# A change to a kernel

A Trainium2 kernel in raw Bass. Each change is traced through the code before it is run; then its result is given, and at the end why.

## The inputs

The reference program's inputs, by name, type and shape:

~~~text
x: float32 [8, 128, 512]
itok_B_3_7: int32 [8]
itok_Bx16_0_63: int32 [8, 16]
itok_B_207_1644: int32 [8]
L0_cond_weight: float32 [8, 512, 512]
L0_attn_wq: float32 [512, 512]
L0_attn_wk: float32 [512, 128]
L0_attn_wv: float32 [512, 128]
L0_attn_wo: float32 [512, 512]
L0_cond2_Wq: float32 [4096, 512]
L0_cond2_Wk: float32 [1024, 512]
L0_cond2_Wv: float32 [1024, 512]
L0_cond2_Wo: float32 [512, 4096]
L0_cond2_q_norm_w: float32 [128]
L0_cond2_k_norm_w: float32 [128]
L0_cond2_k_cache: float32 [64, 32, 8, 128]
L0_cond2_v_cache: float32 [64, 32, 8, 128]
L0_ffn_gate: float32 [8, 16]
L0_ffn_kernel: float32 [512, 512]
L0_ffn_bias: float32 [512]
L0_ffn_lora_A: float32 [16, 32, 512]
L0_ffn_lora_B: float32 [16, 512, 32]
L0_ffn_lora_A_shared: float32 [32, 512]
L0_ffn_lora_B_shared: float32 [512, 32]
~~~

## The kernel

This version passes the check below. Parts that the changes do not touch are left out, as marked.

~~~python
from contextlib import ExitStack
import numpy as np
import concourse.bass as bass
from concourse import mybir
F32 = mybir.dt.float32
R32 = mybir.dt.float32r
BF16 = mybir.dt.bfloat16
I32 = mybir.dt.int32
ALU = mybir.AluOpType
ACT = mybir.ActivationFunctionType
AX = mybir.AxisListType
P = 128
B = 8
D = 512
C = D // P
H1, KV1, HD1 = 32, 8, 16
R1 = H1 // KV1
QKV1 = (H1 + 2 * KV1) * HD1
SCALE1 = HD1 ** -0.5
STEPS = B * KV1
H2, KV2, HD2 = 32, 8, 128
R2 = H2 // KV2
PAGES, PAGE, PAGES_ROW = 64, 32, 16
CACHED = PAGE * PAGES_ROW
KEYS = CACHED + P
KC = KEYS // P
SCALE2 = 1.0 / float(np.sqrt(HD2))
EPS = 1e-6
QC = R2 * HD2
WC = QC + 2 * HD2
GROUPS = KV2 * B
HALF = HD2 // 2
N_LORA, RANK = 16, 32
GJ = 8
LFLAT = D * RANK // GJ
MASKED = -1e30
LOWEST = -3e38
MAGIC_ROUND = 12582912.0
TWO_PI_PARTS = (6.28125, 0.0019350051879882812, 3.019916050561733e-07)
PI_SAFE = 3.1415925
RSQRT_MAGIC = 0x5F3759DF
def build_program(nc, I, out):
    ctx = ExitStack()
    with ctx:
        def sb(name, shape, dt=F32, scope=ctx):
            return scope.enter_context(nc.sbuf_tensor(name, shape, dt))
        def sem(name):
            return ctx.enter_context(nc.semaphore(name))
        x1_dram = nc.dram_tensor("x1_dram", [B, P, D], F32, kind="Internal").ap()
        tabs_dram = nc.dram_tensor("tabs_dram", [B, P, 4 * HD2], F32, kind="Internal").ap()
        aeff_dram = nc.dram_tensor("aeff_dram", [GJ, B, LFLAT], F32, kind="Internal").ap()
        beff_dram = nc.dram_tensor("beff_dram", [GJ, B, LFLAT], F32, kind="Internal").ap()
        bank = [ctx.enter_context(nc.psum_tensor(f"bank{i}", [P, 512], F32)) for i in range(4, 8)]
        pair = [ctx.enter_context(nc.psum_tensor(f"pair{i}", [P, 2, 512], F32)) for i in range(2)]
        b0, b1, b2, b3 = (pair[0][:, 0, :], pair[0][:, 1, :], pair[1][:, 0, :], pair[1][:, 1, :])
        b4, b5, b6, b7 = (t[:, :] for t in bank)
        xT_h = sb("xT_h", [P, C, B * P], R32)
        xT_l = sb("xT_l", [P, C, B * P], R32)
        ident = sb("ident", [P, P])
# ... lines 60 to 67 left out
        lw_raw = s1("lw_raw", [P, C, D])
        lw_h, lw_l = s1("lw_h", [P, C, D], R32), s1("lw_l", [P, C, D], R32)
        wa_h, wa_l = s1("wa_h", [P, C, QKV1], R32), s1("wa_l", [P, C, QKV1], R32)
        wo_h, wo_l = s1("wo_h", [P, C, D], R32), s1("wo_l", [P, C, D], R32)
        xr = [s1(f"xr{k}", [P, C, P]) for k in range(2)]
# ... lines 73 to 78 left out
        causal = s1("causal", [P, P])
        ids = s1("ids", [1, B], I32)
        lens_i = s1("lens_i", [P, B], I32)
        pos = s1("pos", [P, B])
        tok_no = s1("tok_no", [P, 1])
        inv_freq = s1("inv_freq", [P, HALF])
        qw, kw = s1("qw", [P, HD2]), s1("kw", [P, HD2])
        gate_bd = s1("gate_bd", [P, GJ * B])
        acc_flat = acc2[:, :, :].rearrange("p b d -> p (b d)")
        AN = B * HALF
# ... lines 89 to 91 left out
        LH = LFLAT // 2
        la = kv[0][:, :, :].rearrange("p c n -> p (c n)")
        leff = kv[1][0:GJ * B, :, :].rearrange("p c n -> p (c n)")
        raw = ExitStack()
        w_raw, wo_raw = sb("w_raw", [P, C, QKV1], F32, raw), sb("wo_raw", [P, C, D], F32, raw)
        raw.close()
        qT = [s1(f"qT{k}", [P, H1 // 2, P], R32) for k in range(2)]
        kT = [s1(f"kT{k}", [P, KV1 // 2, P], R32) for k in range(2)]
# ... lines 100 to 156 left out
        def ev(name):
            if name not in sems:
                sems[name] = sem(name)
            return sems[name]
        counted = {}
        def after(eng, ins, name, n=1):
            counted[name] = counted.get(name, 0) + n
            ins.then_inc(ev(name), n)
            eng.wait_ge(ev(name), counted[name])
        def wait(eng, name, n):
            if n >= 1:
                eng.wait_ge(ev(name), n)
        def f32(ap):
            return ap.bitcast(F32)
        def split_mm(pe, o, pairs, part=0, parts=1):
            size = len(pairs) // parts
            for n in range(size * part, size * (part + 1)):
                ah, al, bh, bl = pairs[n]
                pe.matmul(o, ah, bh, start=(n == 0), stop=False)
                pe.matmul(o, ah, bl, start=False, stop=False)
                last = pe.matmul(o, al, bh, start=False, stop=(n == len(pairs) - 1))
            return last
        def st_constants(who, e):
            if who == "sp":
                e.dma_start(ids[:, :], I["lora_ids"]).then_inc(ev("ld_ids"), 16)
                e.dma_start(page_ids[:, :], I["page_ids"]).then_inc(ev("ld_pages"), 16)
                e.dma_start(lens_i[:, :], I["lens"].partition_broadcast(P)).then_inc(ev("ld_small"), 16)
                e.dma_start(inv_freq[:, :], I["inv_freq"].partition_broadcast(P)).then_inc(ev("ld_small"), 16)
                e.dma_start(qw[:, :], I["q_norm_w"].partition_broadcast(P)).then_inc(ev("ld_small"), 16)
                e.dma_start(kw[:, :], I["k_norm_w"].partition_broadcast(P)).then_inc(ev("ld_small"), 16)
            if who == "pool":
                after(e, e.memset(ident[:, :], 0.0), "po_setup")
                after(e, e.affine_select(out=ident[:, :], in_=ident[:, :], compare_op=ALU.not_equal,
                                         fill=1.0, base=0, pattern=[[-1, P]], channel_multiplier=1), "po_setup")
                e.tensor_copy(ident_r[:, :], ident[:, :]).then_inc(ev("po_ident"), 1)
                after(e, e.memset(causal[:, :], 0.0), "po_setup")
                e.affine_select(out=causal[:, :], in_=causal[:, :], compare_op=ALU.is_ge, fill=MASKED,
                                base=0, pattern=[[-1, P]], channel_multiplier=1).then_inc(ev("po_causal"), 1)
                e.iota(key_no, pattern=[[1, CACHED]], base=0, channel_multiplier=0,
                       allow_small_or_imprecise_dtypes=True).then_inc(ev("po_iota"), 1)
                e.iota(tok_no[:, :], pattern=[[0, 1]], base=0, channel_multiplier=1,
                       allow_small_or_imprecise_dtypes=True).then_inc(ev("po_iota"), 1)
                e.memset(gate_bd[:, :], 0.0).then_inc(ev("po_gate0"), 1)
                e.memset(key_mask[:, :, CACHED:], 0.0).then_inc(ev("po_mask0"), 1)
        def st_lora_eff(who, e, which):
            src, dst = ((I["lora_a"], aeff_dram), (I["lora_b"], beff_dram))[which // 2]
            half = which % 2
            if who == "sp":
                if which == 0:
                    wait(e, "po_gate0", 1)
                    for j in range(GJ):
                        e.dma_start(gate_bd[N_LORA * j:N_LORA * (j + 1), B * j:B * (j + 1)],
                                    I["gate_t"]).then_inc(ev("ld_gate"), 16)
                wait(e, "pe_leff", 2 * which)
                e.dma_start(la, src[:, LH * half:LH * (half + 1)]).then_inc(ev("ld_la"), 16)
                wait(e, "dv_leff", 2 * (which + 1))
                e.dma_start(dst.rearrange("j b n -> (j b) n")[:, LH * half:LH * (half + 1)], leff)\
                    .then_inc(ev("st_leff"), 16)
            if who == "pe":
                if which == 0:
                    wait(e, "ld_gate", 16 * GJ)
                wait(e, "ld_la", 16 * (which + 1))
                for k in range(2):
                    wait(e, "dv_leff", 2 * which + k - 1)
                    e.matmul((b4, b5)[k][0:GJ * B, :], gate_bd[:, :], la[:, 512 * k:512 * (k + 1)],
                             start=True, stop=True).then_inc(ev("pe_leff"), 1)
            if who == "dve":
                wait(e, "st_leff", 16 * which)
                for k in range(2):
                    wait(e, "pe_leff", 2 * which + k + 1)
                    e.tensor_copy(leff[:, 512 * k:512 * (k + 1)], (b4, b5)[k][0:GJ * B, :]).then_inc(ev("dv_leff"), 1)
        def st_masks(who, e):
            if who == "dve":
                link = lambda ins: after(e, ins, "dv_tab")
                wait(e, "ld_small", 64)
                wait(e, "po_iota", 2)
                link(e.tensor_copy(lens[:, :], lens_i[:, :]))
                link(e.tensor_scalar(out=pos[:, :], in0=lens[:, :], scalar1=tok_no[:, 0:1], scalar2=None, op0=ALU.add))
                wait(e, "po_mask0", 1)
                for b in range(B):
                    e.tensor_scalar(out=key_mask[:, b, 0:CACHED], in0=key_no, scalar1=lens[:, b:b + 1],
                                    scalar2=MASKED, op0=ALU.is_ge, op1=ALU.mult).then_inc(ev("dv_mask"), 1)
        def st_angles(who, e):
# ... lines 240 to 255 left out
        def st_table(who, e, n):
            w, t = ((qw, 0), (qw, 1), (kw, 0), (kw, 1))[n]
            if who == "dve":
# ... lines 259 to 267 left out
                wait(e, "st_tab", 16 * n)
                for half in range(2):
                    f = cos if t == 0 else (ang, sin)[half]
                    part = half if t == 0 else 1 - half
                    e.tensor_tensor(tab[:, :, HALF * half:HALF * (half + 1)], f,
                                    w[:, HALF * part:HALF * (part + 1)].unsqueeze(1).broadcast_to([P, B, HALF]),
                                    ALU.mult).then_inc(ev("dv_tabn"), 1)
            if who == "sp":
                wait(e, "dv_tabn", 2 * (n + 1))
                e.dma_start(tabs_dram[:, :, HD2 * n:HD2 * (n + 1)].rearrange("b p d -> p b d"),
                            tab).then_inc(ev("st_tab"), 16)
        def st_weights1(who, e, kind):
            raw, hi, lo = ((w_raw, wa_h, wa_l), (wo_raw, wo_h, wo_l))[kind]
            if who == "sp":
                e.dma_start(raw[:, :, :], I[("w_qkv1", "w_o1")[kind]]).then_inc(ev("ld_w1"), 16)
            if who == "dve":
                wait(e, "ld_w1", 32)
                after(e, e.tensor_copy(hi[:, :, :], raw[:, :, :]), "dv_w1h")
                e.tensor_tensor(lo[:, :, :], raw[:, :, :], f32(hi[:, :, :]), ALU.subtract).then_inc(ev("dv_w1"), 1)
        turn_bank = {"p0": b6, "p1": b7, "0": b0, "1": b1, "2": b2}
        bank_uses = {}
        def turn_place(key):
            if key[0] == "pt":
                return f"p{key[1] % 2}"
            return "0" if key[0] == "o" else "2" if key[0] == "tq" and key[2] in (1, 3) else "1"
        def turn(key):
            where = turn_place(key)
            order = bank_uses.setdefault(where, [])
            if key not in order:
                order.append(key)
            return where, order.index(key)
        def turn_claim(pe, key):
            where, n = turn(key)
            wait(pe, f"turn_free_{where}", n)
            return turn_bank[where]
        def filled(e, key):
            if key in bank_uses.get(turn_place(key), ()):
                where, n = turn(key)
                wait(e, f"turn_ready_{where}", n + 1)
        def emptied(e, key):
            if key in bank_uses.get(turn_place(key), ()):
                where, n = turn(key)
                wait(e, f"turn_free_{where}", n + 1)
        def turn_ready(ins, key):
            ins.then_inc(ev(f"turn_ready_{turn(key)[0]}"), 1)
        def turn_read(e, key):
            filled(e, key)
            return turn_bank[turn(key)[0]]
        def turn_done(ins, key):
            ins.then_inc(ev(f"turn_free_{turn(key)[0]}"), 1)
        def evac_split(who, e, key, dst_h, dst_l, name):
            if who == "act":
                t = turn_read(e, key)
                e.activation(dst_h, t, ACT.Copy).then_inc(ev(f"ac_{name}"), 1)
            if who == "dve":
                t = turn_read(e, key)
                counted[name] = counted.get(name, 0) + 1
                wait(e, f"ac_{name}", counted[name])
                ins = e.tensor_tensor(dst_l, t, f32(dst_h), ALU.subtract)
                turn_done(ins, key)
        def flat(ap):
            return ap.rearrange("p a b -> p (a b)")
        def st_load1(who, e, b):
            if who == "sp":
                if b == 0:
                    wait(e, "ld_ids", 16)
                    st_load1.regs = [e.alloc_register(f"lora_id{k}") for k in range(B)]
                    e.load(st_load1.regs, ids[0:1, :])
                wait(e, "po_lw", b)
                w = e.snap(st_load1.regs[b], min_val=0, max_val=7)
                e.dma_start(lw_raw[:, :, :], I["lora_w"][bass.ds(w, 1), :, :, :].rearrange("a p c n -> (a p) c n"))\
                    .then_inc(ev("ld_lw"), 16)
                wait(e, "po_x", b - 1)
                e.dma_start(xr[b % 2][:, :, :], I["x_t"][:, :, P * b:P * (b + 1)]).then_inc(ev(f"ld_xr{b % 2}"), 16)
        def st_loadx(who, e, b):
            if who == "sp":
                wait(e, "dv_x1", b - 1)
                e.dma_start(x_in[b % 2][:, :], I["x"][b, :, :]).then_inc(ev(f"ld_x{b % 2}"), 16)
        def st_split1(who, e, b):
            cols = slice(P * b, P * (b + 1))
            if who == "dve":
                wait(e, "ld_lw", 16 * (b + 1))
                wait(e, "pe_cond", b)
                e.tensor_copy(lw_h[:, :, :], lw_raw[:, :, :]).then_inc(ev("dv_lw"), 1)
                wait(e, f"ld_xr{b % 2}", 16 * (b // 2 + 1))
                e.tensor_copy(xT_h[:, :, cols], xr[b % 2][:, :, :]).then_inc(ev("dv_x"), 1)
            if who == "pool":
                wait(e, "dv_lw", b + 1)
                wait(e, "pe_cond", b)
                e.tensor_tensor(lw_l[:, :, :], lw_raw[:, :, :], f32(lw_h[:, :, :]), ALU.subtract).then_inc(ev("po_lw"), 1)
                wait(e, "dv_x", b + 1)
                e.tensor_tensor(xT_l[:, :, cols], xr[b % 2][:, :, :], f32(xT_h[:, :, cols]), ALU.subtract).then_inc(ev("po_x"), 1)
        def st_cond(who, e, b, part):
            cols = slice(P * b, P * (b + 1))
            if who == "pe":
                wait(e, "po_lw", b + 1)
                wait(e, "po_x", b + 1)
                wait(e, "dv_x1", b - 2)
                last = split_mm(e, b0, [(xT_h[:, c, cols], xT_l[:, c, cols], lw_h[:, c, :], lw_l[:, c, :])
                                        for c in range(C)], part, 2)
                if part == 1:
                    last.then_inc(ev("pe_cond"), 1)
            if who == "act" and part == 1:
                wait(e, "pe_cond", b + 1)
                filled(e, ("h", b - 1))
                e.activation(h_sb[:, :], b0, ACT.Copy).then_inc(ev("ac_h"), 1)
        def st_hT(who, e, b):
            if who == "pe":
                wait(e, "ac_h", b + 1)
                t = turn_claim(e, ("h", b))
                for c in range(C):
                    last = e.transpose(t[:, P * c:P * (c + 1)], h_sb[:, P * c:P * (c + 1)], ident[:, :])
                turn_ready(last, ("h", b))
            else:
                if who in ("act", "dve"):
                    wait(e, "pe_qkv", 2 * b)
                evac_split(who, e, ("h", b), flat(hT_h[:, :, :]), flat(hT_l[:, :, :]), "hT")
        def st_q1(who, e, b, part):
            q = b1.rearrange("p (h o d) -> p h o d", h=H1, o=1)
            if who == "pe":
                emptied(e, ("h", b))
                if b == 0:
# ... lines 390 to 399 left out
            if who == "dve" and part == 1:
                wait(e, "ac_qs", b + 1)
                e.tensor_tensor(qs[:, :, 2:4, :], q.broadcast_to([P, H1, 2, HD1]), f32(qs[:, :, 0:2, :]),
                                ALU.subtract).then_inc(ev("dv_qs"), 1)
        def st_kv1(who, e, b):
            k = b2[:, 0:KV1 * HD1].rearrange("p (h o d) -> p h o d", h=KV1, o=1)
# ... lines 406 to 416 left out
            if who == "dve":
                wait(e, "ac_vs", b + 1)
                wait(e, "ac_ks", b + 1)
                e.tensor_tensor(ks[:, :, 1::2, :], k.broadcast_to([P, KV1, 2, HD1]), f32(ks[:, :, 0::2, :]),
                                ALU.subtract).then_inc(ev("dv_ks"), 1)
                e.tensor_tensor(vs[b % 2][:, :, 1, :], v, f32(vs[b % 2][:, :, 0, :]), ALU.subtract).then_inc(ev("dv_vs"), 1)
        def st_tq(who, e, b, k):
            key = ("tq", b, k)
            src = flat(ks[:, :, :, :].rearrange("p h f d -> p h (f d)")) if k == 4 else \
                flat(qs[:, :, :, :].rearrange("p h f d -> p h (f d)"))[:, 512 * k:512 * (k + 1)]
            if who == "pe":
# ... lines 428 to 434 left out
                for j in range(4):
                    last = e.transpose(t[:, P * j:P * (j + 1)], src[:, P * j:P * (j + 1)], ident_r[:, :])
                turn_ready(last, key)
            if who == ("act", "dve")[k % 2]:
                dst = kT[b % 2][:, :, :] if k == 4 else qT[b % 2][:, 4 * k:4 * (k + 1), :]
                t = turn_read(e, key)
                wait(e, "pe_s1", 8 * (b - 1))
                if b == 0:
                    wait(e, "dv_w1", 2)
                ins = e.activation(flat(dst), t, ACT.Copy) if who == "act" else e.tensor_copy(flat(dst), t)
                turn_done(ins, key)
        def st_scores1(who, e, b, s):
            n = 8 * b + s
            half, pr = s % 2, s // 2
            rows = slice(64 * half, 64 * (half + 1))
            sc = (b4, b5)[n % 2]
            if who == "pe":
                if s == 0:
                    for k in range(5):
                        emptied(e, ("tq", b, k))
                if n == 0:
                    wait(e, "dv_leff", 8)
                wait(e, "dv_s1", 4 * (n - 1))
                for r in range(R1):
                    last = e.matmul(sc[:, P * r:P * (r + 1)], qT[b % 2][rows, 4 * pr + r, :],
                                    kT[b % 2][rows, pr, :], start=True, stop=True)
                last.then_inc(ev("pe_s1"), 1)
        def st_max1(who, e, b, s):
            n = 8 * b + s
            sc = (b4, b5)[n % 2]
            if who == "dve":
                wait(e, "pe_s1", n + 1)
                filled(e, ("pt", n - 2))
                if n == 0:
# ... lines 469 to 474 left out
        def st_exp1(who, e, b, s):
            n = 8 * b + s
            if who == "act":
                wait(e, "dv_s1", 4 * (n + 1))
                wait(e, "dv_inv1", b - 1)
                for r in range(R1):
                    e.activation(p1[n % 2][:, r, :], p1[n % 2][:, r, :], ACT.Exp, bias=nm1[n % 2][:, r:r + 1],
                                 scale=-1.0, accum_out=sum1[b % 2][:, R1 * s + r:R1 * s + r + 1])\
                        .then_inc(ev("ac_exp1"), 1)
        def st_pt1(who, e, b, s):
            n = 8 * b + s
            key = ("pt", n)
            if who == "pe":
                wait(e, "ac_exp1", 4 * (n + 1))
                t = turn_claim(e, key)
                for r in range(R1):
                    last = e.transpose(t[:, P * r:P * (r + 1)], p1[n % 2][:, r, :], ident[:, :])
                turn_ready(last, key)
        def st_pt1_evac(who, e, b, s):
            n = 8 * b + s
            key = ("pt", n)
            if who in ("act", "dve"):
                wait(e, "pe_pv1", n - 1)
                evac_split(who, e, key, flat(pt_h[n % 2][:, :, :]), flat(pt_l[n % 2][:, :, :]), "pt1")
        def st_pv1(who, e, b, s):
            n = 8 * b + s
            if who == "pe":
# ... lines 502 to 508 left out
                for r in range(R1):
                    o = (b3, b2)[s // 4][:, 2 * HD1 * (R1 * (s % 4) + r):][:, 0:2 * HD1]
                    v = vs[b % 2][:, s, :, :].rearrange("p a d -> p (a d)")
                    e.matmul(o, pt_h[n % 2][:, r, :], v, start=True, stop=False)
                    last = e.matmul(o, pt_l[n % 2][:, r, :], v, start=False, stop=True)
                last.then_inc(ev("pe_pv1"), 1)
        def st_osum(who, e, b, half):
            if who == "dve":
                wait(e, "pe_pv1", 8 * b + 4 * (half + 1))
                if half == 0:
                    wait(e, "dv_onorm", b)
                e.tensor_reduce(osum[:, 16 * half:16 * (half + 1), :],
                                (b3, b2)[half].rearrange("p (h a d) -> p h d a", h=16, a=2), AX.X, ALU.add)\
                    .then_inc(ev("dv_osum"), 1)
        def st_onorm(who, e, b):
            if who == "dve":
                wait(e, "ac_exp1", 32 * (b + 1))
                e.reciprocal(inv1[:, :], sum1[b % 2][:, :]).then_inc(ev("dv_inv1"), 1)
                wait(e, "dv_inv1", b + 1)
                wait(e, "dv_osum", 2 * (b + 1))
                filled(e, ("o", b - 1))
                e.tensor_tensor(o_sb[:, :].rearrange("p (h d) -> p h d", h=H1), osum[:, :, :],
                                inv1[:, :].unsqueeze(2).broadcast_to([P, H1, HD1]), ALU.mult)\
                    .then_inc(ev("dv_onorm"), 1)
        def st_oT(who, e, b):
            key = ("o", b)
            if who == "pe":
                wait(e, "dv_onorm", b + 1)
                wait(e, "ac_h", min(b + 3, B))
                t = turn_claim(e, key)
                for c in range(C):
                    last = e.transpose(t[:, P * c:P * (c + 1)], o_sb[:, P * c:P * (c + 1)], ident[:, :])
                turn_ready(last, key)
            else:
                if who in ("act", "dve"):
                    wait(e, "pe_wo1", b)
                evac_split(who, e, key, flat(oT_h[:, :, :]), flat(oT_l[:, :, :]), "oT")
        def st_wo1(who, e, b, part):
            if who == "pe":
                emptied(e, ("o", b))
                last = split_mm(e, b0, [(oT_h[:, c, :], oT_l[:, c, :], wo_h[:, c, :], wo_l[:, c, :])
                                        for c in range(C)], part, 2)
                if part == 1:
                    last.then_inc(ev("pe_wo1"), 1)
            if who == "dve" and part == 1:
# ... lines 554 to 556 left out
                wait(e, f"st_x1_{b % 2}", 16 * (b // 2))
                e.tensor_tensor(x1[b % 2][:, :], b0, x_in[b % 2][:, :], ALU.add).then_inc(ev("dv_x1"), 1)
            if who == "sp" and part == 1:
                wait(e, "dv_x1", b + 1)
                e.dma_start(x1_dram[b, :, :], x1[b % 2][:, :]).then_inc(ev(f"st_x1_{b % 2}"), 16)
        def st_x1T(who, e, b):
            key = ("x1", b)
            cols = slice(P * b, P * (b + 1))
            if who == "pe":
                wait(e, "dv_x1", b + 1)
# ... lines 567 to 570 left out
            elif who in ("act", "dve"):
                t = turn_read(e, key).rearrange("p (c t) -> p c t", c=C)
                if who == "act":
                    wait(e, "pe_cond", b + 1)
                    e.activation(xT_h[:, :, cols], t, ACT.Copy).then_inc(ev("ac_x1T"), 1)
                else:
                    wait(e, "ac_x1T", b + 1)
                    turn_done(e.tensor_tensor(xT_l[:, :, cols], t, f32(xT_h[:, :, cols]), ALU.subtract), key)
        def st_phase2(who, e):
            for order in bank_uses.values():
                emptied(e, order[-1])
            wait(e, "st_x1_0", 16 * (B // 2))
            wait(e, "st_x1_1", 16 * (B // 2))
        def st_load2(who, e, i):
            if who == "sp":
                g, b = divmod(i, B)
                if i == 0:
                    wait(e, "ld_pages", 16)
                    wait(e, "st_tab", 64)
                    wait(e, "st_leff", 64)
                    wait(e, "pe_qkv", 2 * B)
                    st_load2.regs = [e.alloc_register(f"page{k}") for k in range(PAGES_ROW)]
# ... lines 593 to 600 left out
                for k in range(PAGES_ROW):
                    page = e.snap(st_load2.regs[k], min_val=0, max_val=PAGES - 1)
                    j, c = k % (P // PAGE), k // (P // PAGE)
                    e.dma_start(kv[i % 2][PAGE * j:PAGE * (j + 1), c, :],
                                I["kv_cache"][g, bass.ds(page, 1), :, :].rearrange("a p n -> (a p) n"))\
                        .then_inc(ev(f"ld_kv{i % 2}"), 16)
        def st_wload(who, e, g, c, kind):
            if who == "sp":
                if g == 0 and c == 0:
                    wait(e, "pe_qkv", 2 * B)
                wait(e, f"po_wg{kind}", C * g + c)
                e.dma_start((wst, wost)[kind][:, :], (I["w_qkv2"], I["w_o2"])[kind][g, :, c, :])\
                    .then_inc(ev(f"ld_wg{kind}"), 16)
        def st_wsplit(who, e, g, c, kind):
            n = C * g + c
            w = g % 2
            raw, hi, lo = ((wst, wg_h[w], wg_l[w]), (wost, wog_h[w], wog_l[w]))[kind]
            if who == "dve":
                wait(e, f"ld_wg{kind}", 16 * (n + 1))
                wait(e, "pe_wo2" if kind else "pe_kv", B * (g - 1))
                e.tensor_copy(hi[:, c, :], raw[:, :]).then_inc(ev(f"dv_wg{kind}"), 1)
            if who == "pool":
                wait(e, f"dv_wg{kind}", n + 1)
                wait(e, "pe_wo2" if kind else "pe_kv", B * (g - 1))
                e.tensor_tensor(lo[:, c, :], raw[:, :], f32(hi[:, c, :]), ALU.subtract).then_inc(ev(f"po_wg{kind}"), 1)
        def st_proj(who, e, i, part):
            g, b = divmod(i, B)
            w = g % 2
            cols = slice(P * b, P * (b + 1))
            if who == "pe":
                if i == 0:
# ... lines 632 to 637 left out
                if part < 2:
                    for c in range(2 * part, 2 * part + 2):
                        e.matmul(b4, xT_h[:, c, cols], wg_h[w][:, c, 0:QC], start=(c == 0), stop=False)
                        e.matmul(b4, xT_h[:, c, cols], wg_l[w][:, c, 0:QC], start=False, stop=False)
                        last = e.matmul(b4, xT_l[:, c, cols], wg_h[w][:, c, 0:QC], start=False, stop=(c == C - 1))
# ... lines 643 to 671 left out
        def st_squares(who, e, i):
            if who == "act":
# ... lines 674 to 681 left out
                wait(e, "pe_pv", KC * (i - 1))
                e.activation(VN_h[i % 2][:, :], b5[:, HD2:2 * HD2], ACT.Copy).then_inc(ev("ac_vn"), 1)
            if who == "dve":
                wait(e, "ac_vn", i + 1)
# ... lines 686 to 720 left out
        def st_k_scale(who, e, i):
            if who == "dve":
                wait(e, "po_rstd", 2 * i + 1)
                wait(e, "po_rope", i + 1)
                e.tensor_scalar(out=qk[:, R2, :, :], in0=qk[:, R2, :, :], scalar1=rstd[:, R2:R2 + 1], scalar2=None,
                                op0=ALU.mult).then_inc(ev("dv_k_scale"), 1)
        def st_tk(who, e, i):
            if who == "pe":
                wait(e, f"ld_kv{i % 2}", 16 * PAGES_ROW * (i // 2 + 1))
                wait(e, "dv_s2", 4 * i)
                for c in range(CACHED // P):
                    last = e.transpose(b0[:, P * c:P * (c + 1)], kv[i % 2][:, c, 0:HD2], ident[:, :])
                last.then_inc(ev("pe_tk"), 1)
        def st_tk_evac(who, e, i):
            if who == "act":
                wait(e, "pe_tk", i + 1)
                wait(e, "pe_s2", 4 * i)
                e.activation(KT_h[:, 0:CACHED], b0, ACT.Copy).then_inc(ev("ac_kt"), 1)
            if who == "dve":
                wait(e, "ac_kt", i + 1)
                e.tensor_tensor(KT_l[:, 0:CACHED], b0, f32(KT_h[:, 0:CACHED]), ALU.subtract).then_inc(ev("dv_kt"), 1)
        def st_tq2(who, e, i):
            if who == "pe":
                wait(e, "dv_s2", 4 * i)
                wait(e, "po_rope", i + 1)
                for h in range(R2):
                    last = e.transpose(b1[:, P * h:P * (h + 1)], qk[:, h, :, :].rearrange("p a d -> p (a d)"),
                                       ident[:, :])
                last.then_inc(ev("pe_tq"), 1)
        def st_tq2_evac(who, e, i):
            if who == "act":
                wait(e, "pe_s2", 4 * i)
                wait(e, "pe_tq", i + 1)
                e.activation(QT_h[:, :], b1, ACT.Copy).then_inc(ev("ac_qt"), 1)
            if who == "dve":
                wait(e, "ac_qt", i + 1)
                e.tensor_tensor(QT_l[:, :], b1, f32(QT_h[:, :]), ALU.subtract).then_inc(ev("dv_qt"), 1)
        def st_tkn(who, e, i):
            if who == "pe":
                wait(e, "dv_q_rope", 2 * (i + 1))
                wait(e, "ac_sq", 5 * (i + 1))
                wait(e, "dv_k_scale", i + 1)
                e.transpose(b4[:, 0:P], qk[:, R2, :, :].rearrange("p a d -> p (a d)"), ident[:, :])\
                    .then_inc(ev("pe_tkn"), 1)
        def st_tkn_evac(who, e, i):
            if who == "act":
                wait(e, "pe_tkn", i + 1)
                wait(e, "pe_s2", 4 * i)
                e.activation(KT_h[:, CACHED:], b4[:, 0:P], ACT.Copy).then_inc(ev("ac_ktn"), 1)
            if who == "dve":
                wait(e, "ac_ktn", i + 1)
                e.tensor_tensor(KT_l[:, CACHED:], b4[:, 0:P], f32(KT_h[:, CACHED:]), ALU.subtract)\
                    .then_inc(ev("dv_ktn"), 1)
        def st_v(who, e, i):
            if who == "dve":
                wait(e, f"ld_kv{i % 2}", 16 * PAGES_ROW * (i // 2 + 1))
                wait(e, "pe_pv", KC * i - 1)
                e.tensor_copy(V_h[:, :, :], kv[i % 2][:, :, HD2:]).then_inc(ev("dv_vh"), 1)
            if who == "pool":
                wait(e, "dv_vh", i + 1)
                e.tensor_tensor(V_l[:, :, :], kv[i % 2][:, :, HD2:], f32(V_h[:, :, :]), ALU.subtract)\
                    .then_inc(ev("po_vl"), 1)
# ... lines 783 to 819 left out
        def st_norm2(who, e, i, h):
            n = 4 * i + h
            if who == "dve":
                wait(e, "ac_exp2", n + 1)
                wait(e, "po_norm", n - 3)
                e.reciprocal(inv2[:, h:h + 1], sum2[:, h:h + 1]).then_inc(ev("dv_inv2"), 1)
            if who == "pool":
                wait(e, "dv_inv2", n + 1)
                e.tensor_tensor(prob[:, h, :], prob[:, h, :], inv2[:, h:h + 1].broadcast_to([P, KEYS]), ALU.mult)\
                    .then_inc(ev("po_norm"), 1)
        def st_pt(who, e, i, c):
            n = KC * i + c
            t = (b6, b7, b2)[n % 3]
            if who == "pe":
                wait(e, "po_norm", 4 * (i + 1))
                wait(e, "dv_s2", 4 * (i + 1))
                wait(e, "dv_pt", n - 2)
                for h in range(R2):
                    last = e.transpose(t[:, P * h:P * (h + 1)], prob[:, h, P * c:P * (c + 1)], ident[:, :])
                last.then_inc(ev("pe_pt"), 1)
        def st_pt_evac(who, e, i, c):
            n = KC * i + c
            t = (b6, b7, b2)[n % 3]
            if who == "act":
                wait(e, "pe_pt", n + 1)
                wait(e, "pe_pv", n - 2)
                e.activation(PT_h[n % 3][:, :], t, ACT.Copy).then_inc(ev("ac_pt"), 1)
            if who == "dve":
                wait(e, "ac_pt", n + 1)
                e.tensor_tensor(PT_l[n % 3][:, :], t, f32(PT_h[n % 3][:, :]), ALU.subtract).then_inc(ev("dv_pt"), 1)
        def st_pv(who, e, i, c):
            n = KC * i + c
            if who == "pe":
# ... lines 853 to 861 left out
                e.matmul(b5, vh, PT_l[k][:, :], start=False, stop=False)
                e.matmul(b5, vl, PT_h[k][:, :], start=False, stop=(c == KC - 1)).then_inc(ev("pe_pv"), 1)
        def st_o(who, e, i, part):
            if who == part == "act":
                wait(e, "pe_pv", KC * (i + 1))
                wait(e, "pe_wo2", i)
                e.activation(OT_h[:, :], b5, ACT.Copy).then_inc(ev("ac_o"), 1)
            if who == part == "dve":
                wait(e, "ac_o", i + 1)
                e.tensor_tensor(OT_l[:, :], b5, f32(OT_h[:, :]), ALU.subtract).then_inc(ev("dv_o"), 1)
        def st_wo2(who, e, i):
            g, b = divmod(i, B)
            if who == "pe":
                wait(e, "dv_o", i + 1)
                wait(e, "dv_s2", min(4 * (i + 2), 4 * GROUPS))
                if b == 0:
                    wait(e, "po_wg1", C * (g + 1))
                split_mm(e, b3, [(OT_h[:, P * h:P * (h + 1)], OT_l[:, P * h:P * (h + 1)],
                                  wog_h[g % 2][:, h, :], wog_l[g % 2][:, h, :]) for h in range(R2)])\
                    .then_inc(ev("pe_wo2"), 1)
        def st_acc(who, e, i):
            g, b = divmod(i, B)
            if who == "dve":
                wait(e, "pe_wo2", i + 1)
                if g == 0:
                    e.tensor_copy(acc2[:, b, :], b3).then_inc(ev("dv_acc"), 1)
                else:
                    wait(e, "dv_acc", i - B + 1)
                    e.tensor_tensor(acc2[:, b, :], b3, acc2[:, b, :], ALU.add).then_inc(ev("dv_acc"), 1)
        def st_ffn_load(who, e):
            if who == "sp":
# ... lines 893 to 895 left out
                wait(e, "po_wg1", C * KV2)
                wait(e, "st_leff", 64)
                for c in range(C):
                    for s in range(2):
                        e.dma_start(a_eff[64 * s:64 * (s + 1), :, c, 0:RANK],
                                    aeff_dram[2 * c + s, :, :].rearrange("b (p r) -> p b r", r=RANK)).then_inc(ev("ld_f"), 16)
                e.dma_start(a_sh[:, :, :], I["a_shared"]).then_inc(ev("ld_f"), 16)
            if who == "dve":
# ... lines 904 to 906 left out
        def st_ffn_kern(who, e, c):
            if who == "sp":
                wait(e, "po_kern", c)
                e.dma_start(kst[:, :], I["ffn_kernel"][:, c, :]).then_inc(ev("ld_kern"), 16)
            if who == "dve":
                wait(e, "ld_kern", 16 * (c + 1))
                e.tensor_copy(kern_h[:, c, :], kst[:, :]).then_inc(ev("dv_kern"), 1)
            if who == "pool":
                wait(e, "dv_kern", c + 1)
                e.tensor_tensor(kern_l[:, c, :], kst[:, :], f32(kern_h[:, c, :]), ALU.subtract).then_inc(ev("po_kern"), 1)
        def st_ffn_a(who, e, n):
            r = slice(2 * n, 2 * n + 2)
            if who == "dve":
                wait(e, "dv_ash", 1)
                e.tensor_copy(a_h[:, r, :, :], a_eff[:, r, :, :]).then_inc(ev("dv_ah"), 1)
            if who == "pool":
                wait(e, "dv_ah", n + 1)
                e.tensor_tensor(a_l[:, r, :, :], a_eff[:, r, :, :], f32(a_h[:, r, :, :]), ALU.subtract).then_inc(ev("po_al"), 1)
        def st_ffn_b(who, e):
            if who == "sp":
                wait(e, "pe_kv", GROUPS)
                wait(e, "st_leff", 64)
                for j in range(GJ):
                    rj = RANK // GJ
                    e.dma_start(b_eff[rj * j:rj * (j + 1), :, :],
                                beff_dram[j, :, :].rearrange("b (r o) -> r b o", o=D)).then_inc(ev("ld_b"), 16)
                for b in range(B):
                    e.dma_start(b_eff[RANK:2 * RANK, b, :], I["b_shared"]).then_inc(ev("ld_b"), 16)
                    e.dma_start(b_eff[2 * RANK:2 * RANK + 1, b, :], I["bias"]).then_inc(ev("ld_b"), 16)
        def st_ones(who, e):
            if who == "pool":
                wait(e, "pe_wo2", GROUPS)
                for k in range(2):
                    e.memset(axT[k][2 * RANK:2 * RANK + 1, :], 1.0).then_inc(ev("po_ones"), 1)
        def st_ffn_T(who, e, b):
            k = b % 2
            t = (b0, b1)[k]
            if who == "sp":
                if b == 0:
                    wait(e, "dv_k_rope", 2 * GROUPS)
# ... lines 947 to 963 left out
            if who == "dve":
                wait(e, "ac_fT", b + 1)
                e.tensor_tensor(flat(oT3_l[k][:, :, :]), t, f32(flat(oT3_h[k][:, :, :])), ALU.subtract).then_inc(ev("dv_fT"), 1)
        def st_ffn_ax(who, e, b):
            k = b % 2
            if who == "pe":
# ... lines 970 to 975 left out
                wait(e, "ac_ax", b - 1)
                split_mm(e, (b4, b5)[k][:, 0:2 * RANK],
                         [(oT3_h[k][:, c, :], oT3_l[k][:, c, :], a_h[:, b, c, :], a_l[:, b, c, :]) for c in range(C)])\
                    .then_inc(ev("pe_ax"), 1)
            if who == "act":
                wait(e, "pe_ax", b + 1)
                wait(e, "pe_axT", b)
                e.activation(ax[:, :], (b4, b5)[k][:, 0:2 * RANK], ACT.Copy).then_inc(ev("ac_ax"), 1)
        def st_ffn_mm(who, e, b):
            k = b % 2
# ... lines 986 to 1011 left out
        def st_ffn_out(who, e, b):
            k = b % 2
            if who == "pe":
                if b == 0:
                    wait(e, "ld_b", 16 * (GJ + 2 * B))
                    wait(e, "po_ones", 2)
                wait(e, "ac_axT", b + 1)
                e.matmul((b2, b3)[k], axT[k][:, :], b_eff[:, b, :], start=False, stop=True).then_inc(ev("pe_out"), 1)
            if who == "dve":
                wait(e, "pe_out", b + 1)
                wait(e, f"ld_x1_{k}", 16 * (b // 2 + 1))
                wait(e, f"st_y{k}", 16 * (b // 2))
                e.tensor_tensor(y[k][:, :], (b2, b3)[k], x1_in[k][:, :], ALU.add).then_inc(ev("dv_y"), 1)
            if who == "sp":
                wait(e, "dv_y", b + 1)
                e.dma_start(out[b, :, :], y[k][:, :]).then_inc(ev(f"st_y{k}"), 16)
        def st_end(who, e):
            if who == "sp":
                for k in range(2):
                    wait(e, f"st_y{k}", 16 * (B // 2))
        plan = []
        ALL = ("sp", "pool", "dve", "act", "pe")
        def add(f, *a, on=ALL):
            plan.append((f, a, on))
        add(st_constants)
        add(st_load1, 0)
        add(st_weights1, 0)
        add(st_weights1, 1)
        add(st_split1, 0)
        add(st_cond, 0, 0)
        add(st_cond, 0, 1)
        add(st_load1, 1)
        add(st_lora_eff, 0)
        add(st_hT, 0)
        add(st_q1, 0, 0)
        add(st_q1, 0, 1)
        add(st_kv1, 0)
        add(st_loadx, 0)
        add(st_lora_eff, 1)
        add(st_lora_eff, 2)
        add(st_lora_eff, 3)
        add(st_split1, 1)
        add(st_load1, 2)
        for k in range(5):
            add(st_tq, 0, k)
        add(st_scores1, 0, 0)
        add(st_max1, 0, 0)
        add(st_cond, 1, 0, on=("pe",))
        add(st_cond, 1, 1, on=("pe",))
        PE, EVAC = ("pe",), ("act", "dve", "sp")
        parts = {
            0: [(st_hT, 1)],
            1: [(st_q1, 1, 0)],
            2: [(st_q1, 1, 1)],
            3: [(st_oT, -1), (st_kv1, 1)],
            4: [(st_wo1, -1, 0), (st_tq, 1, 0), (st_tq, 1, 1)],
            5: [(st_wo1, -1, 1), (st_tq, 1, 2), (st_tq, 1, 3)],
            6: [(st_cond, 2, 0)],
            7: [(st_x1T, -1), (st_cond, 2, 1)],
        }
        for n in range(STEPS + 9):
            b, s = divmod(n, 8)
            def step(f, k):
                if 0 <= k < STEPS:
                    add(f, *divmod(k, 8))
            def row(f, k, *a, on=ALL):
                if 0 <= k < B:
                    add(f, k, *a, on=on)
            step(st_pt1, n - 1)
            step(st_scores1, n + 1)
            for f, r, *a in parts[(n - 1) % 8]:
                row(f, (n - 1) // 8 + r, *a, on=EVAC)
            step(st_exp1, n)
            step(st_max1, n + 1)
            if s == 2:
                row(st_osum, b - 1, 1)
                row(st_onorm, b - 1)
            if s == 6:
                row(st_osum, b, 0)
                row(st_tq, b + 1, 4, on=PE)
            step(st_pt1_evac, n - 1)
            step(st_pv1, n - 2)
            if s == 6:
                row(st_tq, b + 1, 4, on=EVAC)
            for f, r, *a in parts[s]:
                row(f, b + r, *a, on=PE)
            if s == 1:
                row(st_split1, b + 2)
                row(st_loadx, b)
            if s == 2:
                row(st_load1, b + 3)
            if b == B - 1:
                if s < C:
                    add(st_wload, 0, s, 0)
                    add(st_wsplit, 0, s, 0)
                else:
                    add(st_wload, 0, s - C, 1)
                    add(st_wsplit, 0, s - C, 1)
                if s == 7:
                    add(st_load2, 0)
                    for part in range(3):
                        add(st_proj, 0, part)
            if n == 1:
                add(st_masks)
            if n == 3:
                add(st_angles)
            if n in (6, 9, 12, 15):
                add(st_table, n // 3 - 2)
        add(st_phase2)
        split_in = {i: [] for i in range(GROUPS)}
        for g in range(1, KV2):
            for c in range(C):
                split_in[B * (g - 1) + 1 + c].append((g, c, 0))
                split_in[B * (g - 1) + C + 1 + c].append((g, c, 1))
        add(st_load2, 1)
# ... lines 1127 to 1140 left out
        for i in range(GROUPS):
            g, b = divmod(i, B)
            nxt, prev = i + 1 < GROUPS, i > 0
            def if_next(f, *a):
                if nxt:
                    add(f, i + 1, *a)
# ... lines 1147 to 1187 left out
            if n == -1:
                add(st_ffn_load, on=("sp",))
            if n == 0:
                add(st_ffn_load, on=("dve",))
            if 0 <= n + 1 < C:
                add(st_ffn_kern, n + 1, on=("sp",))
            if 0 <= n < C:
                add(st_ffn_kern, n, on=("dve", "pool"))
                add(st_ffn_a, n)
            if n == C:
# ... lines 1198 to 1234 left out
        for f, a, on in plan:
# ... lines 1236 to 1245 left out
        def run(who, e):
            for f, a, on in plan:
                if who in on:
                    f(who, e, *a)
        block = ctx.enter_context(nc.Block())
        @block.sync
        def _(e):
            run("sp", e)
        @block.gpsimd
        def _(e):
            run("pool", e)
        @block.vector
        def _(e):
            run("dve", e)
        @block.scalar
        def _(e):
            run("act", e)
        @block.tensor
        def _(e):
            run("pe", e)
def kernel(**inputs):
# ... lines 1267 to 1272 left out
    def chunks(w):
        return con(w.reshape(-1, P, w.shape[-1]).transpose(1, 0, 2))
# ... lines 1275 to 1307 left out
    I = {k: nc.dram_tensor(f"in_{k}", v.shape, mybir.dt.from_np(v.dtype), kind="ExternalInput").ap()
         for k, v in arrays.items()}
    out = nc.dram_tensor("out_y", (B, P, D), mybir.dt.float32, kind="ExternalOutput").ap()
# ... lines 1311 to 1314 left out
~~~

## The check

Each version is built for the chip and then run in the instruction-level simulator with its race detector on. The run must end, and the outputs must be finite and agree with the reference within bounds. A version can fail by a data race, a semaphore race, a deadlock, NaN or inf, wrong values, a read of memory that it has not written, or a refusal by the build. The simulator fills memory that was never written with NaN and refuses most reads of bytes that still belong to an earlier tile.

## Change 1, to the kernel above

~~~diff
--- before.py
+++ after.py
@@ -178,7 +178,6 @@
             return last
         def st_constants(who, e):
             if who == "sp":
-                e.dma_start(ids[:, :], I["lora_ids"]).then_inc(ev("ld_ids"), 16)
                 e.dma_start(page_ids[:, :], I["page_ids"]).then_inc(ev("ld_pages"), 16)
                 e.dma_start(lens_i[:, :], I["lens"].partition_broadcast(P)).then_inc(ev("ld_small"), 16)
                 e.dma_start(inv_freq[:, :], I["inv_freq"].partition_broadcast(P)).then_inc(ev("ld_small"), 16)
@@ -198,9 +197,7 @@
                        allow_small_or_imprecise_dtypes=True).then_inc(ev("po_iota"), 1)
                 e.memset(gate_bd[:, :], 0.0).then_inc(ev("po_gate0"), 1)
                 e.memset(key_mask[:, :, CACHED:], 0.0).then_inc(ev("po_mask0"), 1)
-        def st_lora_eff(who, e, which):
-            src, dst = ((I["lora_a"], aeff_dram), (I["lora_b"], beff_dram))[which // 2]
-            half = which % 2
+        def st_lora_load(who, e, which):
             if who == "sp":
                 if which == 0:
                     wait(e, "po_gate0", 1)
@@ -208,23 +205,28 @@
                         e.dma_start(gate_bd[N_LORA * j:N_LORA * (j + 1), B * j:B * (j + 1)],
                                     I["gate_t"]).then_inc(ev("ld_gate"), 16)
                 wait(e, "pe_leff", 2 * which)
+                src, half = I[("lora_a", "lora_b")[which // 2]], which % 2
                 e.dma_start(la, src[:, LH * half:LH * (half + 1)]).then_inc(ev("ld_la"), 16)
+        def st_lora_eff(who, e, m, rows_h):
+            which, k = divmod(m, 2)
+            if who == "pe":
+                wait(e, "ac_h", rows_h)
+                if m == 0:
+                    wait(e, "ld_gate", 16 * GJ)
+                wait(e, "ld_la", 16 * (which + 1))
+                wait(e, "dv_leff", m)
+                e.matmul(b0[0:GJ * B, :], gate_bd[:, :], la[:, 512 * k:512 * (k + 1)],
+                         start=True, stop=True).then_inc(ev("pe_leff"), 1)
+            if who == "dve":
+                wait(e, "st_leff", 16 * which)
+                wait(e, "pe_leff", m + 1)
+                e.tensor_copy(leff[:, 512 * k:512 * (k + 1)], b0[0:GJ * B, :]).then_inc(ev("dv_leff"), 1)
+        def st_lora_store(who, e, which):
+            if who == "sp":
+                dst, half = (aeff_dram, beff_dram)[which // 2], which % 2
                 wait(e, "dv_leff", 2 * (which + 1))
                 e.dma_start(dst.rearrange("j b n -> (j b) n")[:, LH * half:LH * (half + 1)], leff)\
                     .then_inc(ev("st_leff"), 16)
-            if who == "pe":
-                if which == 0:
-                    wait(e, "ld_gate", 16 * GJ)
-                wait(e, "ld_la", 16 * (which + 1))
-                for k in range(2):
-                    wait(e, "dv_leff", 2 * which + k - 1)
-                    e.matmul((b4, b5)[k][0:GJ * B, :], gate_bd[:, :], la[:, 512 * k:512 * (k + 1)],
-                             start=True, stop=True).then_inc(ev("pe_leff"), 1)
-            if who == "dve":
-                wait(e, "st_leff", 16 * which)
-                for k in range(2):
-                    wait(e, "pe_leff", 2 * which + k + 1)
-                    e.tensor_copy(leff[:, 512 * k:512 * (k + 1)], (b4, b5)[k][0:GJ * B, :]).then_inc(ev("dv_leff"), 1)
         def st_masks(who, e):
             if who == "dve":
                 link = lambda ins: after(e, ins, "dv_tab")
@@ -279,9 +281,9 @@
         def st_weights1(who, e, kind):
             raw, hi, lo = ((w_raw, wa_h, wa_l), (wo_raw, wo_h, wo_l))[kind]
             if who == "sp":
-                e.dma_start(raw[:, :, :], I[("w_qkv1", "w_o1")[kind]]).then_inc(ev("ld_w1"), 16)
-            if who == "dve":
-                wait(e, "ld_w1", 32)
+                e.dma_start(raw[:, :, :], I[("w_qkv1", "w_o1")[kind]]).then_inc(ev(f"ld_w1_{kind}"), 16)
+            if who == "dve":
+                wait(e, f"ld_w1_{kind}", 16)
                 after(e, e.tensor_copy(hi[:, :, :], raw[:, :, :]), "dv_w1h")
                 e.tensor_tensor(lo[:, :, :], raw[:, :, :], f32(hi[:, :, :]), ALU.subtract).then_inc(ev("dv_w1"), 1)
         turn_bank = {"p0": b6, "p1": b7, "0": b0, "1": b1, "2": b2}
@@ -330,14 +332,15 @@
         def st_load1(who, e, b):
             if who == "sp":
                 if b == 0:
+                    e.dma_start(ids[:, :], I["lora_ids"]).then_inc(ev("ld_ids"), 16)
                     wait(e, "ld_ids", 16)
                     st_load1.regs = [e.alloc_register(f"lora_id{k}") for k in range(B)]
                     e.load(st_load1.regs, ids[0:1, :])
-                wait(e, "po_lw", b)
+                wait(e, "lw_split", b)
                 w = e.snap(st_load1.regs[b], min_val=0, max_val=7)
                 e.dma_start(lw_raw[:, :, :], I["lora_w"][bass.ds(w, 1), :, :, :].rearrange("a p c n -> (a p) c n"))\
                     .then_inc(ev("ld_lw"), 16)
-                wait(e, "po_x", b - 1)
+                wait(e, "x_split", b - 1)
                 e.dma_start(xr[b % 2][:, :, :], I["x_t"][:, :, P * b:P * (b + 1)]).then_inc(ev(f"ld_xr{b % 2}"), 16)
         def st_loadx(who, e, b):
             if who == "sp":
@@ -351,18 +354,20 @@
                 e.tensor_copy(lw_h[:, :, :], lw_raw[:, :, :]).then_inc(ev("dv_lw"), 1)
                 wait(e, f"ld_xr{b % 2}", 16 * (b // 2 + 1))
                 e.tensor_copy(xT_h[:, :, cols], xr[b % 2][:, :, :]).then_inc(ev("dv_x"), 1)
-            if who == "pool":
+            if who == ("pool" if b else "dve"):
                 wait(e, "dv_lw", b + 1)
                 wait(e, "pe_cond", b)
-                e.tensor_tensor(lw_l[:, :, :], lw_raw[:, :, :], f32(lw_h[:, :, :]), ALU.subtract).then_inc(ev("po_lw"), 1)
+                e.tensor_tensor(lw_l[:, :, :], lw_raw[:, :, :], f32(lw_h[:, :, :]), ALU.subtract).then_inc(ev("lw_split"), 1)
                 wait(e, "dv_x", b + 1)
-                e.tensor_tensor(xT_l[:, :, cols], xr[b % 2][:, :, :], f32(xT_h[:, :, cols]), ALU.subtract).then_inc(ev("po_x"), 1)
+                e.tensor_tensor(xT_l[:, :, cols], xr[b % 2][:, :, :], f32(xT_h[:, :, cols]), ALU.subtract).then_inc(ev("x_split"), 1)
         def st_cond(who, e, b, part):
             cols = slice(P * b, P * (b + 1))
             if who == "pe":
-                wait(e, "po_lw", b + 1)
-                wait(e, "po_x", b + 1)
+                wait(e, "lw_split", b + 1)
+                wait(e, "x_split", b + 1)
                 wait(e, "dv_x1", b - 2)
+                if b == 2:
+                    wait(e, "dv_leff", 4)
                 last = split_mm(e, b0, [(xT_h[:, c, cols], xT_l[:, c, cols], lw_h[:, c, :], lw_l[:, c, :])
                                         for c in range(C)], part, 2)
                 if part == 1:
@@ -452,8 +457,6 @@
                 if s == 0:
                     for k in range(5):
                         emptied(e, ("tq", b, k))
-                if n == 0:
-                    wait(e, "dv_leff", 8)
                 wait(e, "dv_s1", 4 * (n - 1))
                 for r in range(R1):
                     last = e.matmul(sc[:, P * r:P * (r + 1)], qT[b % 2][rows, 4 * pr + r, :],
@@ -535,6 +538,8 @@
             if who == "pe":
                 wait(e, "dv_onorm", b + 1)
                 wait(e, "ac_h", min(b + 3, B))
+                if b < 2:
+                    wait(e, "dv_leff", 6 + 2 * b)
                 t = turn_claim(e, key)
                 for c in range(C):
                     last = e.transpose(t[:, P * c:P * (c + 1)], o_sb[:, P * c:P * (c + 1)], ident[:, :])
@@ -1033,27 +1038,26 @@
         ALL = ("sp", "pool", "dve", "act", "pe")
         def add(f, *a, on=ALL):
             plan.append((f, a, on))
+        add(st_load1, 0)
         add(st_constants)
-        add(st_load1, 0)
-        add(st_weights1, 0)
-        add(st_weights1, 1)
+        add(st_weights1, 0, on=("sp",))
+        add(st_weights1, 1, on=("sp",))
         add(st_split1, 0)
+        add(st_load1, 1)
+        add(st_weights1, 0, on=("dve",))
         add(st_cond, 0, 0)
         add(st_cond, 0, 1)
-        add(st_load1, 1)
-        add(st_lora_eff, 0)
         add(st_hT, 0)
         add(st_q1, 0, 0)
         add(st_q1, 0, 1)
         add(st_kv1, 0)
-        add(st_loadx, 0)
-        add(st_lora_eff, 1)
-        add(st_lora_eff, 2)
-        add(st_lora_eff, 3)
         add(st_split1, 1)
-        add(st_load1, 2)
         for k in range(5):
             add(st_tq, 0, k)
+        add(st_weights1, 1, on=("dve",))
+        add(st_loadx, 0)
+        add(st_load1, 2)
+        add(st_lora_load, 0)
         add(st_scores1, 0, 0)
         add(st_max1, 0, 0)
         add(st_cond, 1, 0, on=("pe",))
@@ -1069,6 +1073,7 @@
             6: [(st_cond, 2, 0)],
             7: [(st_x1T, -1), (st_cond, 2, 1)],
         }
+        lora_ticks = (1, 2, 4, 5, 9, 10, 17, 18)
         for n in range(STEPS + 9):
             b, s = divmod(n, 8)
             def step(f, k):
@@ -1081,6 +1086,8 @@
             step(st_scores1, n + 1)
             for f, r, *a in parts[(n - 1) % 8]:
                 row(f, (n - 1) // 8 + r, *a, on=EVAC)
+            if n - 1 in lora_ticks:
+                add(st_lora_eff, lora_ticks.index(n - 1), 0, on=("dve",))
             step(st_exp1, n)
             step(st_max1, n + 1)
             if s == 2:
@@ -1111,6 +1118,13 @@
                     add(st_load2, 0)
                     for part in range(3):
                         add(st_proj, 0, part)
+            if n in lora_ticks:
+                add(st_lora_eff, lora_ticks.index(n), b + 2, on=PE)
+            if n in (3, 6, 11, 19):
+                which = (3, 6, 11, 19).index(n)
+                add(st_lora_store, which)
+                if which < 3:
+                    add(st_lora_load, which + 1)
             if n == 1:
                 add(st_masks)
             if n == 3:
~~~

### Trace

1. The diff, in order.
 - `st_constants`: the `ids` DMA leaves. It now opens `st_load1` at b=0 (`ids`, `ld_ids`).
 - `st_lora_eff` becomes `st_lora_load` (SP: `gate_bd`, `la`), `st_lora_eff` by half m (PE/DVE, now bank b0 instead of b4/b5, sems `pe_leff`, `dv_leff`) and `st_lora_store` (SP: `st_leff`).
 - `st_weights1`: `ld_w1` splits into `ld_w1_0` and `ld_w1_1`.
 - `po_lw`/`po_x` are renamed `lw_split`/`x_split`; for b=0 the low split runs on DVE.
 - `st_cond`: new names, plus `dv_leff` 4 at b==2.
 - `st_scores1`: the `dv_leff` 8 wait leaves. `st_oT`: `dv_leff` 6+2b for b<2.
 - Plan: the prologue is reordered, with `st_weights1` added separately for SP and DVE; `lora_ticks` spread the lora work over the steps.

2. `ids`. SP issues the DMA, then `wait(e, "ld_ids", 16)`, then `e.load(st_load1.regs, ids[0:1, :])`. There is one increment of 16 and one wait of 16, before the register load. `page_ids` stays under `ld_pages`. Nothing is missing here.

3. Lora on b0: does it collide with the other users of b0? In phase 1 these are `st_cond`, `st_wo1` and turns of place "0", that is key `("o", b)`.
 - m=0 at n=1, m=1 at n=2: rows_h=2, so PE waits `ac_h` 2. ACT has by then read cond(1) out of b0; its instruction is in the plan at n=0 through parts[7] with row -1+2=1.
 - m=2 at n=4, m=3 at n=5; cond(2) at n=6 waits `dv_leff` 4, after both copies.
 - m=4, 5 at n=9, 10 wait `ac_h` 3 (cond(2) read). oT(0) at n=11 waits `dv_leff` 6. wo1(0) follows it at n=12 and 13, and cond(3) at n=14 waits `dv_x1` 1.
 - m=6, 7 at n=17, 18 wait `ac_h` 4; oT(1) at n=19 waits `dv_leff` 8.
 Between halves, `wait(e, "dv_leff", m)` orders matmul m after copy m-1. Each b0 handover therefore has a wait.

4. `la` and `leff` reuse. Load `which` waits `pe_leff` 2·which: 0, 2, 4, 6. Matmul m waits `ld_la` 16·(which+1), and the next load is issued only after both matmuls of the current half, so each count is exact. DVE writes `leff` after `st_leff` 16·which, and the store waits `dv_leff` 2, 4, 6, 8. SP stores sit at n=3, 6, 11, 19, and the DVE copies of m=1, 3, 5, 7 are planned earlier in those same steps. This chain has no cycle in itself. `st_leff` still totals 64 for `st_load2` and the FFN.

5. Removed wait in `st_scores1`: `dv_leff` 8 protected b4/b5 from the lora matmuls. Those matmuls no longer touch b4 or b5, so its reason is gone.

6. The renamed splits. For b=0, DVE does the `tensor_copy` with `dv_lw`, then waits `dv_lw` 1 before subtracting, and likewise `dv_x` 1. The Trainium skill, "VectorE: DVE Perf Modes", says a same-engine read after write needs a semaphore; these waits supply it. For b≥1 the increment comes from Pool. Does a wait mix increments of two engines? Pool's b=1 increment waits `pe_cond` 1, which follows PE's `lw_split` 1 and `x_split` 1 waits, so the DVE increments come first. `lw_raw` reload for b=1 waits `lw_split` 1. It closes.

7. `st_weights1` semaphores. Each kind has its own DMA and its own wait of 16, so kind 0 need not wait for `wo_raw`. The old common count of 32 was whole; the new counts are whole too.

8. `w_raw` and `wo_raw` live in a scope that is closed (`raw.close()`) before `qT` and `kT` are allocated, so `qT`/`kT` can be given the same bytes. The guard is in `st_tq`:
 `if b == 0: wait(e, "dv_w1", 2)`
 placed before `e.activation(flat(dst), ...)` or `e.tensor_copy(flat(dst), t)`. The diff leaves those lines as they are. Who raises `dv_w1` to 2? The printed increment is the last line of `st_weights1`, once per kind, on DVE.

9. DVE's program in the new prologue, from the plan (`run` walks `plan` in order):
 - `st_constants`: nothing on DVE.
 - `st_split1, 0`: copies and subtractions.
 - `st_weights1, 0, on=("dve",)`: `dv_w1` becomes 1.
 - `st_hT, 0`, `st_q1, 0, 1`, `st_kv1, 0`: low halves.
 - `st_split1, 1`.
 - `st_tq, 0, 0..4`.
 - `st_weights1, 1, on=("dve",)`: `dv_w1` would become 2.
 In the old plan both `st_weights1` entries stood ahead of every `st_tq`, so the value was already 2.

10. Which `st_tq` entries does DVE execute? `if who == ("act", "dve")[k % 2]` gives DVE k=1 and k=3. At k=1 with b=0:
 - `turn_read` waits for PE's transposes.
 - `wait(e, "pe_s1", 8 * (b - 1))` has n=-8, and `wait` emits nothing for n<1.
 - `wait(e, "dv_w1", 2)`: the value is 1. The increment to 2 belongs to the DVE `tensor_tensor` of kind 1, which stands after this wait in the same in-order stream.
 DVE waits for its own later instruction. Could another increment reach 2? No other printed line raises `dv_w1`; the omitted parts of `st_q1`, `st_kv1` and `st_tq` are not printed, and nothing printed hints at an increment there. `after(..., "dv_w1h")` raises a different name.

11. The others follow. ACT's k=0 evacuation has the same `dv_w1` 2 wait and stops. PE's `st_tq` at k=2 waits in `turn_claim` for that evacuation and stops. SP and Pool can issue further, but neither is seen to raise `dv_w1`. If an omitted line of `st_q1` on PE also waits `dv_w1` 2, the stop merely comes sooner. The omitted lines after `for f, a, on in plan:` lie before `run`, whose printed body still follows plan order.

12. Weighing. The b0 sharing, the `la`/`leff` ring and the split renames hold by their waits. The plan move of `st_weights1, 1` on DVE behind `st_tq, 0, k`, with `wait(e, "dv_w1", 2)` kept, blocks DVE on every schedule, before scores of step 0. No earlier race was found on the way. The forecast is a deadlock, with DVE held at `dv_w1` 2 while it stands at 1.

Verdict before the run: it deadlocks (chance of passing: 3 in 100).

### Result

The version failed with a data race.

~~~text
RaceCondition: Single-core race (core 0)
READ(ident) without proper synchronization with prior op WRITE(ident) which is Pool instruction #7, but this READ is only synchronized with Pool instructions through #4.
Prior Instruction I-9706 :  PL TensorScalarAffineSelect out=[dt.float32@ident_set:[[128, 128], [1, 128]]] in=[R[Pool_val_1065353216_9707], dt.float32@ident_set:[[128, 128], [1, 128]]] base=0 pattern=[[-1, 128]] channel_multiplier=1 compare_op=AluOpType.not_equal fill_value=nan  update:S[po_setup]++1
Current Instruction I-22152 :  PE Matmult wait:S[ac_h]>=1 out=[dt.float32@pair0_set+512:[[1024, 128], [1, 128]]] in=[dt.float32@ident_set:[[128, 128], [1, 128]], dt.float32@h_sb_set:[[512, 128], [1, 128]]] start_tensor_calc=True stop_tensor_calc=True is_transpose=True tile_size=(128, 128) tile_position=(0, 0) 
~~~

## Trying a fix

The message: PE's first `st_hT` transpose, waiting `ac_h` 1, reads `ident` unordered after Pool #7, the `affine_select` that fills it; PE is ordered only through Pool #4. Formerly `st_cond` waited on Pool's split of b=0, which follows the whole of `st_constants` on Pool. The line `if who == ("pool" if b else "dve"):` moves that split to DVE, so the order is lost. PE needs its own wait for `po_ident` 1, whose copy follows `po_setup` 2; set here, it covers every later transpose. The race hides the deadlock of steps 9 and 10: `dv_w1` 2 before kind 1 on DVE. Kind 1 must precede `st_tq`; directly after `st_hT` also serves a likely `dv_w1` wait in the left-out lines of `st_q1`.

~~~diff
--- before.py
+++ after.py
@@ -380,4 +380,6 @@
             if who == "pe":
                 wait(e, "ac_h", b + 1)
+                if b == 0:
+                    wait(e, "po_ident", 1)
                 t = turn_claim(e, ("h", b))
                 for c in range(C):
@@ -1049,4 +1051,5 @@
         add(st_cond, 0, 1)
         add(st_hT, 0)
+        add(st_weights1, 1, on=("dve",))
         add(st_q1, 0, 0)
         add(st_q1, 0, 1)
@@ -1055,5 +1058,4 @@
         for k in range(5):
             add(st_tq, 0, k)
-        add(st_weights1, 1, on=("dve",))
         add(st_loadx, 0)
         add(st_load1, 2)
~~~

`po_ident` 1 follows both the fill of `ident` and its copy to `ident_r`, and Pool reaches it without waiting for another engine. DVE now raises `dv_w1` to 2 before any `st_tq`; SP issues both weight loads early and each has its own count. The risk lies in left-out lines: another reader of Pool's constants, such as `causal`, may have leaned on the old order, or a buffer may share bytes with the now later use of `la` and `leff`. A pass is more likely. Chance of passing: 73 in 100.

The patched version failed with a data race.

~~~text
RaceCondition: Single-core race (core 0)
WRITE(x_in0) without proper synchronization with prior op WRITE(x_in0) that updates ld_x0 to 16, but this WRITE only waited on ld_x0 >= 0. Both are SDMA packets (numbered per (queue, engine) ring, over the whole run, in the order their producers registered them): prior is packets on HWDGE queue of SP (qSPDynamicHW) engines 0,1,2,3,4,5,6,7,8,9,10,11,12,13,14,15 (#12 on engine 0); current is packets on HWDGE queue of SP (qSPDynamicHW) engines 0,1,2,3,4,5,6,7,8,9,10,11,12,13,14,15 (#24 on engine 0): same ring (engine 0), but no packet from #12 up to (not including) #24 carries DMB or WB, and a bi [cut]
[cut]
~~~

### A second try, on top of the first

The first fault is gone; the run now shows another that it hid. Two SP loads write `x_in0`: the prologue's `add(st_loadx, 0)`, which raises `ld_x0` to 16, and `row(st_loadx, b)` at n=1, b=0. The second waited on `ld_x0` >= 0 only; the rest of the message is cut. One ring does not order writes. Formerly lora loads stood between them: SP waited on `dv_leff`, which follows `ld_la` of a load issued after the first `x_in0` load on SP's rings. Moving `add(st_loadx, 0)` and spreading the lora work removed that. A repair must make the second load wait for `ld_x0` 16. Dropping a load would change the counts that DVE likely reads in left-out lines of `st_wo1`; a wait keeps them.

~~~diff
--- before.py
+++ after.py
@@ -343,7 +343,8 @@
                 wait(e, "x_split", b - 1)
                 e.dma_start(xr[b % 2][:, :, :], I["x_t"][:, :, P * b:P * (b + 1)]).then_inc(ev(f"ld_xr{b % 2}"), 16)
-        def st_loadx(who, e, b):
+        def st_loadx(who, e, b, loaded=0):
             if who == "sp":
                 wait(e, "dv_x1", b - 1)
+                wait(e, f"ld_x{b % 2}", 16 * loaded)
                 e.dma_start(x_in[b % 2][:, :], I["x"][b, :, :]).then_inc(ev(f"ld_x{b % 2}"), 16)
         def st_split1(who, e, b):
@@ -1107,5 +1108,5 @@
             if s == 1:
                 row(st_split1, b + 2)
-                row(st_loadx, b)
+                row(st_loadx, b, int(b == 0))
             if s == 2:
                 row(st_load1, b + 3)
~~~

At n=1 SP waits until the prologue's load has raised `ld_x0` to 16, so the second write follows the first; that load needs nothing later, so SP cannot stop there. All other rows pass 0 and emit no wait, and the total of `ld_x0` is unchanged. What remains is a further order lost with the lora moves, in left-out lines or shared buffers such as those of the tables. A pass is more likely than not. Chance of passing: 70 in 100.

The patched version passed the check.

The run confirms that both races are gone; it was not run on a chip. The wait for `ld_x0` 16 cures the second race. The second try's "must" is too strong: dropping the prologue's extra `add(st_loadx, 0)` may be another cure, and keeping it rests on a guess at left-out counts. The first try's "so the order is lost" is incomplete: `ld_gate` moved too. The `st_weights1` hunk was not tested alone.

## Why change 1 failed

Before the change two paths ordered PE behind Pool's fill of `ident`: `po_lw` 1 and `po_x` 1 in `st_cond`, and `ld_gate` and `ld_la` in `st_lora_eff`, planned ahead of `st_hT`; SP issues the DMAs that raise these last two after `po_gate0` 1. The change removes the first and moves the second to n=1.

The overview skill page says that engines run in parallel and synchronize only through semaphores, so a chip may also transpose with an unfinished `ident`.

The second race goes by another rule: a write after an earlier write is not ordered within one ring, nor across engines. The DMA skill page makes a semaphore increment land only after every earlier write from that engine. So before the change SP's `dv_leff` waits, reached through a later `la` load, covered the first `x_in0` load as well.

The trace in hindsight. Step 6 went wrong. It checked DVE's same-engine waits, the order of the DVE and Pool increments and the reload of `lw_raw`, and said "It closes", without asking what else PE had learned from Pool through `po_lw` 1. Step 3 likewise moved the lora work without listing `ld_gate` as a wait lost before `st_hT`. No step visited `ident[:, :]` in `st_hT`, so step 12's "No earlier race was found" rested on an unvisited read. Its statement that the split renames hold by their waits is false for the same reason: the move of the b=0 split took away an order that `st_hT` needed.

No step set the prologue's `add(st_loadx, 0)` beside `row(st_loadx, b)` at n=1, which loads the same buffer again. Step 4 followed SP's lora waits for `la` and `leff` alone, not for the other DMAs that they had ordered.

Steps 8 to 10 stand on the printed code: DVE waits `dv_w1` 2 ahead of its own second increment. No run showed this deadlock, since the race at `st_hT` was reported first and the first try already moved the entry. The patched version plans `st_weights1, 1` on DVE right after `st_hT, 0`, ahead of every `st_tq`.

To carry over. When a producer moves to another engine, or a block with waits moves later, list every later read or write of the same bytes that the old waits ordered by transitivity, constants such as `ident` and DMA targets such as `x_in0` included, and find what still orders each.
